# A change to a kernel

A Trainium2 kernel in raw Bass. Each change is traced through the code before it is run; then its result is given, and at the end why.

## The inputs

The reference program's inputs, by name, type and shape:

~~~text
x: float32 [16, 64, 128]
ctx_512: float32 [16, 64, 64]
itok_BxS2xS_0_7: int32 [16, 64, 64]
L0_xattn_proj_in: float32 [8, 256, 128]
L0_xattn_proj_out: float32 [8, 128, 256]
L0_ffn_w_gate: int32 [384, 128]
L0_ffn_w_up: int32 [384, 128]
L0_ffn_w_down: int32 [128, 384]
~~~

## The kernel

This version passes the check below.

~~~python
import concourse.bass as bass
from concourse import mybir
from contextlib import ExitStack
def xattn_ffn_program(
    nc: bass.Bass,
    x_tok: bass.AP,
    x_feat: bass.AP,
    ctx_kt: bass.AP,
    ids_kt: bass.AP,
    w_experts: bass.AP,
    w_ffn: bass.AP,
    out_feat: bass.AP,
):
    f32 = mybir.dt.float32
    f32r = mybir.dt.float32r
    i32 = mybir.dt.int32
    ALU = mybir.AluOpType
    ACT = mybir.ActivationFunctionType
    P = 128
    E = w_experts.shape[1]
    T = x_feat.shape[1]
    N = 512
    Q = N // 2
    HALVES = T // N
    TILES = T // P
    TPH = N // P
    STEPS = HALVES * E
    CH = w_experts.shape[2] // 2 // P
    M = STEPS * CH
    HR = 4
    LAG = 3
    MR = 3
    FC = w_ffn.shape[1] // 3 // P
    QUARTERS = T // Q
    K = QUARTERS * FC
    HI_BY_DVE = (K - 1,)
    BY_POOL = (0, 1, 2, 3, 4, 5, 7, 9)
    GROUPS = [range(0, 2), range(2, TPH), range(TPH, TILES), range(TILES, TILES + TPH),
              range(TILES + TPH, TILES + TPH + 2), range(TILES + TPH + 2, 2 * TILES)]
    BEHIND = 3
    OTHER_BANK = (1, 5)
    BY_DVE = [2, 2, 0, 0, 2, 0]
    ROUTING_AT = 5
    WARM = 9
    EPS = 1e-5
    SCALE = 1.0 / 127.0
    with ExitStack() as ctx:
        def sb(name, shape, dt=f32):
            return ctx.enter_context(nc.sbuf_tensor(name, shape, dt))
        def bank(name):
            return ctx.enter_context(nc.psum_tensor(name, [P, N], f32))
        def sem(name):
            return ctx.enter_context(nc.semaphore(name))
        xt = sb("xt", [P, TILES, P])
        acc = sb("acc", [P, T])
        cw = sb("cw", [P, T])
        ids = sb("ids", [P, T], i32)
        we = sb("we", [P, E, 2 * CH * P])
        wf = sb("wf", [P, 3 * FC * P], i32)
        ident = sb("ident", [P, P])
        ones = sb("ones", [P, P], f32r)
        zero = sb("zero", [P, N], f32r)
        neg_half = sb("neg_half", [P, TPH])
        table = sb("table", [P, 1])
        stats = sb("stats", [P, 2 * TILES, 6])
        mv = sb("mv", [P, 2 * TILES, 2])
        veps = sb("veps", [P, 2 * TILES])
        rstd = sb("rstd", [P, 2 * TILES])
        shift = sb("shift", [P, 2 * TILES])
        xn = sb("xn", [P, 2 * TILES, P])
        nh = sb("nh", [P, 2 * T], f32r)
        nl = sb("nl", [P, 2 * T], f32r)
        weh = sb("weh", [P, E, 2 * CH * P], f32r)
        wel = sb("wel", [P, E, 2 * CH * P], f32r)
        wff = sb("wff", [P, 3 * FC * P])
        wfh = sb("wfh", [P, 3 * FC * P], f32r)
        wfl = sb("wfl", [P, 3 * FC * P], f32r)
        chl = sb("chl", [P, T], f32r)
        msk = sb("msk", [P, MR, N], f32r)
        gbc = sb("gbc", [P, 2, N])
        gated = sb("gated", [P, 2, N])
        hh = sb("hh", [P, HR, N], f32r)
        hl = sb("hl", [P, HR, N], f32r)
        sg = sb("sg", [P, HR, Q])
        prod = sb("prod", [P, HR, Q])
        fh = sb("fh", [P, K, Q], f32r)
        fl = sb("fl", [P, K, Q], f32r)
        res = sb("res", [P, T])
        hid = [bank(f"hid{i}") for i in range(HR)]
        outp = [bank(f"outp{i}") for i in range(2)]
        gate_ps = bank("gate_ps")
        tr_ps = bank("tr_ps")
        x0_in = [sem(f"x0_in{i}") for i in range(2)]
        x1_in = sem("x1_in")
        cw_in = [sem(f"cw_in{h}") for h in range(HALVES)]
        ids_in = [sem(f"ids_in{h}") for h in range(HALVES)]
        we_in = [sem(f"we_in{e}") for e in range(E)]
        wf_in = sem("wf_in")
        acc_in = sem("acc_in")
        zero_ready = sem("zero_ready")
        zeroed = sem("zeroed")
        ones_ready = sem("ones_ready")
        ident_ready = sem("ident_ready")
        stats_ready = sem("stats_ready")
        aggr_ready = sem("aggr_ready")
        veps_ready = sem("veps_ready")
        rstd_ready = sem("rstd_ready")
        shift_ready = sem("shift_ready")
        y_turned = sem("y_turned")
        n_turned = sem("n_turned")
        norm_ready = sem("norm_ready")
        norm_act_ready = sem("norm_act_ready")
        nh_ready = sem("nh_ready")
        nl_ready = sem("nl_ready")
        w_float = sem("w_float")
        w_hi = sem("w_hi")
        w_lo = sem("w_lo")
        chi_ready = sem("chi_ready")
        chl_ready = sem("chl_ready")
        mask_ready = sem("mask_ready")
        gate_done = sem("gate_done")
        gbc_ready = sem("gbc_ready")
        hid_done = sem("hid_done")
        hh_ready = sem("hh_ready")
        hl_ready = sem("hl_ready")
        out_done = sem("out_done")
        gated_ready = sem("gated_ready")
        acc_done = sem("acc_done")
        acc_last = sem("acc_last")
        up_done = sem("up_done")
        sg_ready = sem("sg_ready")
        prod_ready = sem("prod_ready")
        fh_ready = sem("fh_ready")
        fl_pool_ready = sem("fl_pool_ready")
        fl_ready = sem("fl_ready")
        down_done = sem("down_done")
        res_ready = sem("res_ready")
        stored = sem("stored")
        block = ctx.enter_context(nc.Block())
        def half(t, h):
            return t[:, h * N:(h + 1) * N]
        def quarter(t, q):
            return t[:, q * Q:(q + 1) * Q]
        def group_cols(g):
            return slice(GROUPS[g].start * P, GROUPS[g].stop * P)
        def group_bank(g):
            return gate_ps if g in OTHER_BANK else tr_ps
        def turned_tile(g, i):
            b = i - GROUPS[g].start
            return group_bank(g)[:, b * P:(b + 1) * P]
        def ffn_block(b):
            return slice(b * FC * P, (b + 1) * FC * P)
        def lo_taken(engine, k):
            by_pool = sum(1 for j in BY_POOL if j <= k)
            if k in BY_POOL:
                engine.wait_ge(fl_pool_ready, by_pool)
            else:
                engine.wait_ge(fl_ready, k + 1 - by_pool)
        @block.sync
        def _(sp):
            def load_weights_of_choices(h):
                sp.dma_start(half(cw, h), half(ctx_kt, h)).then_inc(cw_in[h], 16)
            def load_choices(h):
                sp.dma_start(half(ids, h), half(ids_kt, h)).then_inc(ids_in[h], 16)
            def load_expert(e):
                sp.dma_start(we[:, e, :], w_experts[:, e, :]).then_inc(we_in[e], 16)
            for i in range(2):
                sp.dma_start(xt[:, 2 * i:2 * i + 2, :], x_tok[:, 2 * i:2 * i + 2, :]).then_inc(x0_in[i], 16)
            load_expert(0)
            load_expert(1)
            load_weights_of_choices(0)
            load_expert(2)
            load_choices(0)
            sp.dma_start(xt[:, TPH:TILES, :], x_tok[:, TPH:TILES, :]).then_inc(x1_in, 16)
            load_expert(3)
            sp.dma_start(acc[:, :], x_feat).then_inc(acc_in, 16)
            for e in range(4, E):
                load_expert(e)
            load_weights_of_choices(1)
            load_choices(1)
            sp.dma_start(wf[:, :], w_ffn).then_inc(wf_in, 16)
            for q in range(QUARTERS):
                sp.wait_ge(res_ready, q + 1)
                sp.dma_start(quarter(out_feat, q), quarter(res, q)).then_inc(stored, 16)
            sp.wait_ge(stored, 16 * QUARTERS)
        @block.gpsimd
        def _(pool):
            def lo_expert(e):
                pool.wait_ge(w_hi, e + 1)
                for parts in ((0, 1), (1, 2)) if e < 2 else ((0, 2),):
                    c = slice(parts[0] * CH * P, parts[1] * CH * P)
                    nc.gpsimd.tensor_tensor(wel[:, e, c], we[:, e, c], weh[:, e, c].bitcast(f32),
                                            ALU.subtract).then_inc(w_lo, parts[1] - parts[0])
            def lo_routing(h):
                pool.wait_ge(acc_done, ROUTING_AT + 1)
                pool.wait_ge(chi_ready, h + 1)
                low = half(chl, h)[P // 2:P, :]
                nc.gpsimd.tensor_tensor(low, half(cw, h)[P // 2:P, :], low.bitcast(f32),
                                        ALU.subtract).then_inc(chl_ready, 1)
            def lo_ffn(b):
                pool.wait_ge(w_float, b + 1)
                pool.wait_ge(w_hi, E + b + 1)
                c = ffn_block(b)
                nc.gpsimd.tensor_tensor(wfl[:, c], wff[:, c], wfh[:, c].bitcast(f32),
                                        ALU.subtract).then_inc(w_lo, 1)
            def reciprocal_root(g):
                pool.wait_ge(veps_ready, g + 1)
                r = slice(GROUPS[g].start, GROUPS[g].stop)
                nc.gpsimd.tensor_tensor(rstd[:, r], veps[:, r], neg_half[:, 0:len(GROUPS[g])],
                                        ALU.pow).then_inc(rstd_ready, 1)
            def accumulate(n, c=slice(0, N)):
                if n == 0:
                    pool.wait_ge(acc_in, 16)
                else:
                    pool.wait_ge(acc_done, n)
                if n == ROUTING_AT + 1:
                    pool.wait_ge(chl_ready, HALVES)
                pool.wait_ge(gated_ready, n + 1)
                a = half(acc, n // E)[:, c]
                nc.gpsimd.tensor_tensor(a, a, gated[:, n % 2, c], ALU.add).then_inc(acc_done, 1)
            def lo_prod(k):
                pool.wait_ge(fh_ready, k + 1)
                nc.gpsimd.tensor_tensor(fl[:, k, :], prod[:, k % HR, :], fh[:, k, :].bitcast(f32),
                                        ALU.subtract).then_inc(fl_pool_ready, 1)
            nc.gpsimd.memset(zero[:, :].bitcast(f32), 0.0).then_inc(zero_ready, 1)
            nc.gpsimd.memset(ident[:, :], 0.0).then_inc(zeroed, 1)
            nc.gpsimd.memset(neg_half[:, :], -0.5).then_inc(zeroed, 1)
            nc.gpsimd.memset(ones[:, :].bitcast(f32), 1.0).then_inc(ones_ready, 1)
            pool.wait_ge(zeroed, 2)
            nc.gpsimd.affine_select(out=ident[:, :], in_=ident[:, :], compare_op=ALU.not_equal, fill=1.0,
                                    base=0, pattern=[[-1, P]], channel_multiplier=1).then_inc(ident_ready, 1)
            reciprocal_root(0)
            reciprocal_root(1)
            for e in range(3):
                lo_expert(e)
            for n in range(STEPS - 1):
                if n == 0:
                    lo_expert(3)
                    lo_expert(4)
                    reciprocal_root(2)
                elif n + 4 < E:
                    lo_expert(n + 4)
                if E + 3 <= n < E + 6:
                    lo_ffn(n - E - 3)
                accumulate(n, slice(0, N) if n < STEPS - 2 else slice(Q, N))
                if n == ROUTING_AT:
                    lo_routing(1)
                if n == E:
                    reciprocal_root(3)
            reciprocal_root(4)
            reciprocal_root(5)
            for k in BY_POOL:
                lo_prod(k)
        @block.scalar
        def _(act):
            def hi_expert(e):
                act.wait_ge(we_in[e], 16)
                nc.scalar.activation(weh[:, e, :], we[:, e, :], ACT.Copy).then_inc(w_hi, 1)
            def float_ffn(b):
                act.wait_ge(wf_in, 16)
                c = ffn_block(b)
                nc.scalar.activation(wff[:, c], wf[:, c], ACT.Copy).then_inc(w_float, 1)
            def hi_ffn(b):
                act.wait_ge(wf_in, 16)
                c = ffn_block(b)
                nc.scalar.activation(wfh[:, c], wf[:, c], ACT.Copy).then_inc(w_hi, 1)
            def hi_routing(h):
                act.wait_ge(cw_in[h], 16)
                nc.scalar.activation(half(chl, h), half(cw, h), ACT.Copy).then_inc(chi_ready, 1)
            def normalise(g, j):
                act.wait_ge(shift_ready, g + 1)
                act.wait_ge(rstd_ready, g + 1)
                i = GROUPS[g][j]
                src = xt[:, i, :] if i < TILES else turned_tile(g, i)
                nc.scalar.activation(xn[:, i, :], src, ACT.Identity, bias=shift[:, i:i + 1],
                                     scale=rstd[:, i:i + 1]).then_inc(norm_act_ready, 1)
            def hi_norm(g):
                act.wait_ge(n_turned, g + 1)
                c = group_cols(g)
                nc.scalar.activation(nh[:, c], group_bank(g)[:, 0:c.stop - c.start],
                                     ACT.Copy).then_inc(nh_ready, 1)
            def gate_copy(n):
                act.wait_ge(gate_done, n + 1)
                if n >= 2:
                    act.wait_ge(gated_ready, n - 1)
                nc.scalar.activation(gbc[:, n % 2, :], gate_ps[:, :], ACT.Copy).then_inc(gbc_ready, 1)
            def hi_hidden(m):
                act.wait_ge(hid_done, m + 1)
                if m >= HR:
                    act.wait_ge(out_done, m - HR + 1)
                nc.scalar.activation(hh[:, m % HR, :], hid[m % HR][:, :], ACT.Relu).then_inc(hh_ready, 1)
            def silu(k):
                act.wait_ge(up_done, k + 1)
                if k >= HR:
                    act.wait_ge(prod_ready, k - HR + 1)
                nc.scalar.activation(sg[:, k % HR, :], hid[k % HR][:, 0:Q], ACT.Silu,
                                     scale=SCALE).then_inc(sg_ready, 1)
            def hi_prod(k):
                act.wait_ge(prod_ready, k + 1)
                nc.scalar.activation(fh[:, k, :], prod[:, k % HR, :], ACT.Copy).then_inc(fh_ready, 1)
            act.wait_ge(ones_ready, 1)
            nc.scalar.activation(table[:, :], ones[:, 0:1].bitcast(f32), ACT.Silu)
            hi_expert(0)
            hi_expert(1)
            hi_norm(0)
            hi_norm(1)
            hi_expert(2)
            for m in range(M):
                n = m // CH
                if m == 13:
                    hi_norm(2)
                if m == 30:
                    hi_norm(3)
                hi_hidden(m)
                if 8 <= m < 8 + TPH:
                    normalise(2, m - 8)
                if 25 <= m < 25 + TPH:
                    normalise(3, m - 25)
                if m % CH:
                    if n >= 1:
                        gate_copy(n - 1)
                    if E - 1 <= n < E + 2:
                        float_ffn(n + 1 - E)
                    if n == 0:
                        hi_expert(3)
                else:
                    if 1 <= n and n + 3 < E:
                        hi_expert(n + 3)
                    if n == ROUTING_AT:
                        hi_routing(1)
                    if E <= n < E + 3:
                        hi_ffn(n - E)
            gate_copy(STEPS - 1)
            silu(0)
            silu(1)
            hi_prod(0)
            silu(2)
            hi_prod(1)
            silu(3)
            normalise(5, 0)
            normalise(5, 1)
            hi_norm(4)
            silu(4)
            hi_prod(2)
            hi_norm(5)
            silu(5)
            hi_prod(3)
            hi_prod(4)
            hi_prod(5)
            silu(6)
            for k in range(7, K):
                silu(k)
                if k - 1 not in HI_BY_DVE:
                    hi_prod(k - 1)
        @block.vector
        def _(dve):
            def layernorm_stats(g, part=None):
                if g >= BEHIND:
                    dve.wait_ge(y_turned, g - BEHIND + 1)
                else:
                    dve.wait_ge((*x0_in, x1_in)[g], 16)
                tiles = GROUPS[g] if part is None else GROUPS[g][2 * part:2 * part + 2]
                for i in tiles:
                    src = xt[:, i, :] if i < TILES else turned_tile(g, i)
                    nc.vector.bn_stats(stats[:, i, :], src).then_inc(stats_ready, 1)
                for i in tiles:
                    dve.wait_ge(stats_ready, i + 1)
                    nc.vector.bn_aggr(mv[:, i, :], stats[:, i, :]).then_inc(aggr_ready, 1)
                if part == 0:
                    return
                dve.wait_ge(aggr_ready, GROUPS[g].stop)
                r = slice(GROUPS[g].start, GROUPS[g].stop)
                nc.vector.tensor_scalar(veps[:, r], mv[:, r, 1], EPS, None, ALU.add).then_inc(veps_ready, 1)
            def normalise(g):
                dve.wait_ge(rstd_ready, g + 1)
                r = slice(GROUPS[g].start, GROUPS[g].stop)
                nc.vector.scalar_tensor_tensor(out=shift[:, r], in0=mv[:, r, 0], scalar=-1.0, in1=rstd[:, r],
                                               op0=ALU.mult, op1=ALU.mult).then_inc(shift_ready, 1)
                for i in GROUPS[g][:BY_DVE[g]]:
                    src = xt[:, i, :] if i < TILES else turned_tile(g, i)
                    nc.vector.tensor_scalar(xn[:, i, :], src, mv[:, i, 0:1], rstd[:, i:i + 1],
                                            ALU.subtract, ALU.mult).then_inc(norm_ready, 1)
            def lo_norm(g):
                dve.wait_ge(nh_ready, g + 1)
                c = group_cols(g)
                nc.vector.tensor_tensor(nl[:, c], group_bank(g)[:, 0:c.stop - c.start], nh[:, c].bitcast(f32),
                                        ALU.subtract).then_inc(nl_ready, 1)
            def split_routing(h):
                dve.wait_ge(cw_in[h], 16)
                nc.vector.tensor_copy(half(chl, h), half(cw, h)).then_inc(chi_ready, 1)
                dve.wait_ge(chi_ready, h + 1)
                low = half(chl, h)[P // 2:P, :]
                nc.vector.tensor_tensor(low, half(cw, h)[P // 2:P, :], low.bitcast(f32),
                                        ALU.subtract).then_inc(chl_ready, 1)
            def mask(n):
                h = n // E
                if n % E == 0:
                    dve.wait_ge(ids_in[h], 16)
                    dve.wait_ge(chl_ready, h + 1)
                if n >= MR:
                    dve.wait_ge(gate_done, n - MR + 1)
                nc.vector.scalar_tensor_tensor(out=msk[:, n % MR, :], in0=half(ids, h), scalar=float(n % E),
                                               in1=half(chl, h).bitcast(f32),
                                               op0=ALU.is_equal, op1=ALU.mult).then_inc(mask_ready, 1)
            def lo_hidden(m):
                dve.wait_ge(hh_ready, m + 1)
                nc.vector.scalar_tensor_tensor(out=hl[:, m % HR, :], in0=hid[m % HR][:, :], scalar=0.0,
                                               in1=hh[:, m % HR, :].bitcast(f32),
                                               op0=ALU.max, op1=ALU.subtract).then_inc(hl_ready, 1)
            def apply_gate(n, c=slice(0, N)):
                dve.wait_ge(out_done, CH * (n + 1))
                dve.wait_ge(gbc_ready, n + 1)
                if n >= 2:
                    dve.wait_ge(acc_done, n - 1)
                nc.vector.tensor_tensor(gated[:, n % 2, c], outp[n % 2][:, c], gbc[:, n % 2, c],
                                        ALU.mult).then_inc(gated_ready, 1)
            def accumulate(n, c):
                a = half(acc, n // E)[:, c]
                nc.vector.tensor_tensor(a, a, gated[:, n % 2, c], ALU.add).then_inc(acc_last, 1)
            def multiply(k):
                dve.wait_ge(sg_ready, k + 1)
                if k >= HR:
                    lo_taken(dve, k - HR)
                nc.vector.tensor_tensor(prod[:, k % HR, :], hid[k % HR][:, Q:N], sg[:, k % HR, :],
                                        ALU.mult).then_inc(prod_ready, 1)
            def lo_prod(k):
                if k in HI_BY_DVE:
                    dve.wait_ge(prod_ready, k + 1)
                    nc.vector.tensor_copy(fh[:, k, :], prod[:, k % HR, :]).then_inc(fh_ready, 1)
                dve.wait_ge(fh_ready, k + 1)
                nc.vector.tensor_tensor(fl[:, k, :], prod[:, k % HR, :], fh[:, k, :].bitcast(f32),
                                        ALU.subtract).then_inc(fl_ready, 1)
            def finish(q):
                dve.wait_ge(down_done, FC * (q + 1))
                nc.vector.scalar_tensor_tensor(out=quarter(res, q), in0=outp[q % 2][:, 0:Q],
                                               scalar=SCALE * SCALE, in1=quarter(acc, q),
                                               op0=ALU.mult, op1=ALU.add).then_inc(res_ready, 1)
            left, right = slice(0, Q), slice(Q, N)
            layernorm_stats(0)
            layernorm_stats(1)
            normalise(0)
            normalise(1)
            lo_norm(0)
            lo_norm(1)
            split_routing(0)
            for m in range(M):
                if m in (4, 5):
                    layernorm_stats(2, m - 4)
                if m == 7:
                    normalise(2)
                if m == 14:
                    lo_norm(2)
                if m in (22, 23):
                    layernorm_stats(3, m - 22)
                if m == 25:
                    normalise(3)
                if m == 31:
                    lo_norm(3)
                lo_hidden(m)
                if m % CH == 0:
                    mask(m // CH)
                    if m > LAG:
                        apply_gate((m - LAG) // CH)
            apply_gate(STEPS - 2)
            dve.wait_ge(acc_done, STEPS - 2)
            dve.wait_ge(gated_ready, STEPS - 1)
            accumulate(STEPS - 2, left)
            apply_gate(STEPS - 1, left)
            dve.wait_ge(acc_last, 1)
            dve.wait_ge(gated_ready, STEPS)
            accumulate(STEPS - 1, left)
            apply_gate(STEPS - 1, right)
            dve.wait_ge(acc_done, STEPS - 1)
            dve.wait_ge(gated_ready, STEPS + 1)
            accumulate(STEPS - 1, right)
            layernorm_stats(4)
            multiply(0)
            layernorm_stats(5)
            multiply(1)
            normalise(4)
            normalise(5)
            multiply(2)
            multiply(3)
            lo_norm(4)
            multiply(4)
            multiply(5)
            lo_norm(5)
            multiply(6)
            for k in range(7, K):
                multiply(k)
                if k - 1 not in BY_POOL:
                    lo_prod(k - 1)
                if k in (9, 10):
                    finish(k - 9)
            lo_prod(K - 1)
            finish(2)
            finish(3)
        @block.tensor
        def _(pe):
            def warm_up():
                pe.wait_ge(zero_ready, 1)
                for _ in range(WARM):
                    nc.tensor.matmul(outp[1][:, :], zero[:, 0:P], zero[:, :], start=True, stop=True)
            def turn_norm(g):
                if g == 0:
                    pe.wait_ge(ident_ready, 1)
                elif g == 2:
                    pe.wait_ge(nl_ready, 1)
                if BY_DVE[g]:
                    pe.wait_ge(norm_ready, sum(BY_DVE[:g + 1]))
                if BY_DVE[g] < len(GROUPS[g]):
                    pe.wait_ge(norm_act_ready, GROUPS[g].stop - sum(BY_DVE[:g + 1]))
                for i in GROUPS[g]:
                    last = nc.tensor.transpose(turned_tile(g, i), xn[:, i, :], ident[:, :])
                last.then_inc(n_turned, 1)
            def turn_y(g):
                if g in OTHER_BANK:
                    pe.wait_ge(gbc_ready, STEPS)
                else:
                    pe.wait_ge(nl_ready, g)
                if g == BEHIND:
                    pe.wait_ge(acc_done, E)
                else:
                    pe.wait_ge(acc_last, g - BEHIND + 1)
                for i in GROUPS[g]:
                    c = (i - TILES) * P
                    last = nc.tensor.transpose(turned_tile(g, i), acc[:, c:c + P], ident[:, :])
                last.then_inc(y_turned, 1)
            def gate(n):
                if n == 0:
                    pe.wait_ge(ones_ready, 1)
                    pe.wait_ge(nl_ready, 2)
                else:
                    pe.wait_ge(gbc_ready, n)
                pe.wait_ge(mask_ready, n + 1)
                nc.tensor.matmul(gate_ps[:, :], ones[:, :], msk[:, n % MR, :],
                                 start=True, stop=True).then_inc(gate_done, 1)
            def by_hi(dst, wh, wl, xh, start=True):
                nc.tensor.matmul(dst, wh, xh, start=start, stop=False)
                nc.tensor.matmul(dst, wl, xh, start=False, stop=False)
            def by_lo(dst, wh, xl, stop=True):
                return nc.tensor.matmul(dst, wh, xl, start=False, stop=stop)
            def first_products_by_quarters():
                pe.wait_ge(w_lo, 1)
                for q in range(2):
                    pe.wait_ge(nh_ready, q + 1)
                    for m in range(CH):
                        w = slice(m * P, (m + 1) * P)
                        by_hi(quarter(hid[m], q), weh[:, 0, w], wel[:, 0, w], quarter(nh, q))
                        if m == 0:
                            pe.wait_ge(nl_ready, q + 1)
                        last = by_lo(quarter(hid[m], q), weh[:, 0, w], quarter(nl, q))
                        if q == 1:
                            last.then_inc(hid_done, 1)
            def first_product(m):
                n, c = m // CH, m % CH
                h, e = n // E, n % E
                if c == 0 and h == 0:
                    pe.wait_ge(w_lo, 2 * e + 1)
                if c == 0 and e == 0:
                    pe.wait_ge(nh_ready, BEHIND)
                if m >= HR:
                    pe.wait_ge(hl_ready, m - HR + 1)
                w = slice(c * P, (c + 1) * P)
                by_hi(hid[m % HR][:, :], weh[:, e, w], wel[:, e, w], half(nh, h))
                if c == 0 and e == 0:
                    pe.wait_ge(nl_ready, BEHIND)
                by_lo(hid[m % HR][:, :], weh[:, e, w], half(nl, h)).then_inc(hid_done, 1)
            def second_product(m):
                n, c = m // CH, m % CH
                e = n % E
                if c == 0 and n < E:
                    pe.wait_ge(w_lo, 2 * e + 2)
                if c == 0 and n >= 2:
                    pe.wait_ge(gated_ready, n - 1)
                pe.wait_ge(hh_ready, m + 1)
                w = slice((CH + c) * P, (CH + c + 1) * P)
                by_hi(outp[n % 2][:, :], weh[:, e, w], wel[:, e, w], hh[:, m % HR, :], start=(c == 0))
                pe.wait_ge(hl_ready, m + 1)
                by_lo(outp[n % 2][:, :], weh[:, e, w], hl[:, m % HR, :],
                      stop=(c == CH - 1)).then_inc(out_done, 1)
            def gate_up(k):
                q, c = k // FC, k % FC
                if k == 0:
                    pe.wait_ge(w_lo, 2 * E + 3)
                if k < HR:
                    pe.wait_ge(hl_ready, M - HR + k + 1)
                else:
                    pe.wait_ge(prod_ready, k - HR + 1)
                if c == 0:
                    pe.wait_ge(nh_ready, BEHIND + max(1, q))
                    pe.wait_ge(nl_ready, BEHIND + max(1, q))
                xh, xl = (quarter(t, QUARTERS + q) for t in (nh, nl))
                for b in range(2):
                    w = slice((b * FC + c) * P, (b * FC + c + 1) * P)
                    dst = quarter(hid[k % HR], b)
                    by_hi(dst, wfh[:, w], wfl[:, w], xh)
                    last = by_lo(dst, wfh[:, w], xl)
                last.then_inc(up_done, 1)
            def down(k):
                q, c = k // FC, k % FC
                if c == 0:
                    if q == 0:
                        pe.wait_ge(gated_ready, STEPS - 1)
                    elif q == 1:
                        pe.wait_ge(gated_ready, STEPS + 1)
                    else:
                        pe.wait_ge(res_ready, q - 1)
                w = slice((2 * FC + c) * P, (2 * FC + c + 1) * P)
                dst = outp[q % 2][:, 0:Q]
                pe.wait_ge(fh_ready, k + 1)
                by_hi(dst, wfh[:, w], wfl[:, w], fh[:, k, :], start=(c == 0))
                lo_taken(pe, k)
                by_lo(dst, wfh[:, w], fl[:, k, :], stop=(c == FC - 1)).then_inc(down_done, 1)
            warm_up()
            turn_norm(0)
            turn_norm(1)
            first_products_by_quarters()
            for m in range(CH, M + LAG):
                if m == 13:
                    turn_norm(2)
                if m == 22:
                    turn_y(3)
                if m == 30:
                    turn_norm(3)
                if m < M:
                    first_product(m)
                if m >= LAG:
                    second_product(m - LAG)
                if m % CH and m > CH and m < M:
                    gate(m // CH - 1)
                if m == M:
                    gate(STEPS - 1)
            gate_up(0)
            gate_up(1)
            turn_y(4)
            gate_up(2)
            turn_y(5)
            gate_up(3)
            gate_up(4)
            gate_up(5)
            down(0)
            turn_norm(4)
            turn_norm(5)
            down(1)
            gate_up(6)
            down(2)
            gate_up(7)
            gate_up(8)
            down(3)
            down(4)
            down(5)
            for k in range(9, K):
                gate_up(k)
            for k in range(6, K):
                down(k)
def kernel(x, ctx_512, itok_BxS2xS_0_7, L0_xattn_proj_in, L0_xattn_proj_out,
           L0_ffn_w_gate, L0_ffn_w_up, L0_ffn_w_down):
    import numpy as np
    import concourse.bacc as bacc
    from concourse import mybir
    from concourse.bass_utils import run_bass_kernel_spmd
    P = 128
    x = np.asarray(x)
    B, S, D = x.shape
    T = B * S
    win, wout = np.asarray(L0_xattn_proj_in), np.asarray(L0_xattn_proj_out)
    E, HID, _ = win.shape
    CH = HID // P
    rows = x.reshape(T, D)
    w_experts = np.concatenate(
        [win.transpose(2, 0, 1), wout.reshape(E, D, CH, P).transpose(3, 0, 2, 1).reshape(P, E, CH * D)], axis=2)
    down = np.asarray(L0_ffn_w_down).T
    w_ffn = np.concatenate(
        [np.asarray(L0_ffn_w_gate).T, np.asarray(L0_ffn_w_up).T,
         down.reshape(-1, P, D).transpose(1, 0, 2).reshape(P, -1)], axis=1)
    def choices_first(a):
        a = np.asarray(a).transpose(1, 0, 2).reshape(-1, T)
        return np.concatenate([a, a], axis=0)
    arrays = {
        "x_tok": rows.reshape(T // P, P, D).transpose(1, 0, 2),
        "x_feat": rows.T,
        "ctx_kt": choices_first(ctx_512),
        "ids_kt": choices_first(itok_BxS2xS_0_7),
        "w_experts": w_experts,
        "w_ffn": w_ffn,
    }
    arrays = {k: np.ascontiguousarray(v) for k, v in arrays.items()}
    nc = bacc.Bacc("TRN2", target_bir_lowering=False, num_devices=1)
    ins = [nc.dram_tensor(k, v.shape, mybir.dt.from_np(v.dtype), kind="ExternalInput").ap()
           for k, v in arrays.items()]
    out = nc.dram_tensor("out_feat", (D, T), mybir.dt.float32, kind="ExternalOutput").ap()
    xattn_ffn_program(nc, *ins, out)
    r = run_bass_kernel_spmd(nc, [arrays], core_ids=[0])
    return np.ascontiguousarray(r.results[0]["out_feat"].T).reshape(B, S, D)
~~~

## The check

Each version is built for the chip and then run in the instruction-level simulator with its race detector on. The run must end, and the outputs must be finite and agree with the reference within bounds. A version can fail by a data race, a semaphore race, a deadlock, NaN or inf, wrong values, a read of memory that it has not written, or a refusal by the build. The simulator fills memory that was never written with NaN and refuses most reads of bytes that still belong to an earlier tile.

## Change 1, to the kernel above

~~~diff
--- before.py
+++ after.py
@@ -29,6 +29,7 @@
     M = STEPS * CH
     HR = 4
     LAG = 3
+    PR = 6
     MR = 3
     FC = w_ffn.shape[1] // 3 // P
     QUARTERS = T // Q
@@ -39,7 +40,7 @@
               range(TILES + TPH, TILES + TPH + 2), range(TILES + TPH + 2, 2 * TILES)]
     BEHIND = 3
     OTHER_BANK = (1, 5)
-    BY_DVE = [2, 2, 0, 0, 2, 0]
+    BY_DVE = [2, 2, 0, 0, 0, 0]
     ROUTING_AT = 5
     WARM = 9
     EPS = 1e-5
@@ -82,7 +83,7 @@
         hh = sb("hh", [P, HR, N], f32r)
         hl = sb("hl", [P, HR, N], f32r)
         sg = sb("sg", [P, HR, Q])
-        prod = sb("prod", [P, HR, Q])
+        prod = sb("prod", [P, PR, Q])
         fh = sb("fh", [P, K, Q], f32r)
         fl = sb("fl", [P, K, Q], f32r)
         res = sb("res", [P, T])
@@ -134,7 +135,9 @@
         fl_pool_ready = sem("fl_pool_ready")
         fl_ready = sem("fl_ready")
         down_done = sem("down_done")
+        sum_scaled = sem("sum_scaled")
         res_ready = sem("res_ready")
+        res_last = sem("res_last")
         stored = sem("stored")
         block = ctx.enter_context(nc.Block())
         def half(t, h):
@@ -180,7 +183,10 @@
             load_choices(1)
             sp.dma_start(wf[:, :], w_ffn).then_inc(wf_in, 16)
             for q in range(QUARTERS):
-                sp.wait_ge(res_ready, q + 1)
+                if q < QUARTERS - 1:
+                    sp.wait_ge(res_ready, q + 1)
+                else:
+                    sp.wait_ge(res_last, 1)
                 sp.dma_start(quarter(out_feat, q), quarter(res, q)).then_inc(stored, 16)
             sp.wait_ge(stored, 16 * QUARTERS)
         @block.gpsimd
@@ -222,6 +228,10 @@
                 pool.wait_ge(fh_ready, k + 1)
                 nc.gpsimd.tensor_tensor(fl[:, k, :], prod[:, k % HR, :], fh[:, k, :].bitcast(f32),
                                         ALU.subtract).then_inc(fl_pool_ready, 1)
+            def add_rest(q):
+                pool.wait_ge(sum_scaled, q + 1)
+                nc.gpsimd.tensor_tensor(quarter(res, q), quarter(res, q), quarter(acc, q),
+                                        ALU.add).then_inc(res_ready, 1)
             nc.gpsimd.memset(zero[:, :].bitcast(f32), 0.0).then_inc(zero_ready, 1)
             nc.gpsimd.memset(ident[:, :], 0.0).then_inc(zeroed, 1)
             nc.gpsimd.memset(neg_half[:, :], -0.5).then_inc(zeroed, 1)
@@ -251,6 +261,9 @@
             reciprocal_root(5)
             for k in BY_POOL:
                 lo_prod(k)
+                if k in (7, 9):
+                    add_rest((k - 7) // 2)
+            add_rest(2)
         @block.scalar
         def _(act):
             def hi_expert(e):
@@ -298,6 +311,10 @@
             def hi_prod(k):
                 act.wait_ge(prod_ready, k + 1)
                 nc.scalar.activation(fh[:, k, :], prod[:, k % HR, :], ACT.Copy).then_inc(fh_ready, 1)
+            def scale_sum(q):
+                act.wait_ge(down_done, FC * (q + 1))
+                nc.scalar.activation(quarter(res, q), outp[q % 2][:, 0:Q], ACT.Copy,
+                                     scale=SCALE * SCALE).then_inc(sum_scaled, 1)
             act.wait_ge(ones_ready, 1)
             nc.scalar.activation(table[:, :], ones[:, 0:1].bitcast(f32), ACT.Silu)
             hi_expert(0)
@@ -336,22 +353,25 @@
             hi_prod(0)
             silu(2)
             hi_prod(1)
+            normalise(4, 0)
+            normalise(4, 1)
             silu(3)
+            hi_prod(2)
             normalise(5, 0)
             normalise(5, 1)
             hi_norm(4)
             silu(4)
-            hi_prod(2)
+            hi_prod(3)
             hi_norm(5)
             silu(5)
-            hi_prod(3)
             hi_prod(4)
-            hi_prod(5)
-            silu(6)
-            for k in range(7, K):
+            for k in range(6, K):
                 silu(k)
                 if k - 1 not in HI_BY_DVE:
                     hi_prod(k - 1)
+                if k in (8, 10):
+                    scale_sum((k - 8) // 2)
+            scale_sum(2)
         @block.vector
         def _(dve):
             def layernorm_stats(g, part=None):
@@ -419,8 +439,8 @@
                 nc.vector.tensor_tensor(a, a, gated[:, n % 2, c], ALU.add).then_inc(acc_last, 1)
             def multiply(k):
                 dve.wait_ge(sg_ready, k + 1)
-                if k >= HR:
-                    lo_taken(dve, k - HR)
+                if k >= PR:
+                    lo_taken(dve, k - PR)
                 nc.vector.tensor_tensor(prod[:, k % HR, :], hid[k % HR][:, Q:N], sg[:, k % HR, :],
                                         ALU.mult).then_inc(prod_ready, 1)
             def lo_prod(k):
@@ -434,7 +454,7 @@
                 dve.wait_ge(down_done, FC * (q + 1))
                 nc.vector.scalar_tensor_tensor(out=quarter(res, q), in0=outp[q % 2][:, 0:Q],
                                                scalar=SCALE * SCALE, in1=quarter(acc, q),
-                                               op0=ALU.mult, op1=ALU.add).then_inc(res_ready, 1)
+                                               op0=ALU.mult, op1=ALU.add).then_inc(res_last, 1)
             left, right = slice(0, Q), slice(Q, N)
             layernorm_stats(0)
             layernorm_stats(1)
@@ -466,35 +486,32 @@
             dve.wait_ge(gated_ready, STEPS - 1)
             accumulate(STEPS - 2, left)
             apply_gate(STEPS - 1, left)
+            apply_gate(STEPS - 1, right)
             dve.wait_ge(acc_last, 1)
             dve.wait_ge(gated_ready, STEPS)
             accumulate(STEPS - 1, left)
-            apply_gate(STEPS - 1, right)
             dve.wait_ge(acc_done, STEPS - 1)
             dve.wait_ge(gated_ready, STEPS + 1)
             accumulate(STEPS - 1, right)
+            multiply(0)
             layernorm_stats(4)
-            multiply(0)
+            multiply(1)
             layernorm_stats(5)
-            multiply(1)
             normalise(4)
+            multiply(2)
             normalise(5)
-            multiply(2)
             multiply(3)
             lo_norm(4)
             multiply(4)
+            lo_norm(5)
             multiply(5)
-            lo_norm(5)
             multiply(6)
             for k in range(7, K):
                 multiply(k)
                 if k - 1 not in BY_POOL:
                     lo_prod(k - 1)
-                if k in (9, 10):
-                    finish(k - 9)
             lo_prod(K - 1)
-            finish(2)
-            finish(3)
+            finish(QUARTERS - 1)
         @block.tensor
         def _(pe):
             def warm_up():
@@ -605,7 +622,7 @@
                     elif q == 1:
                         pe.wait_ge(gated_ready, STEPS + 1)
                     else:
-                        pe.wait_ge(res_ready, q - 1)
+                        pe.wait_ge(sum_scaled, q - 1)
                 w = slice((2 * FC + c) * P, (2 * FC + c + 1) * P)
                 dst = outp[q % 2][:, 0:Q]
                 pe.wait_ge(fh_ready, k + 1)
@@ -633,26 +650,20 @@
                     gate(STEPS - 1)
             gate_up(0)
             gate_up(1)
+            gate_up(2)
             turn_y(4)
-            gate_up(2)
             turn_y(5)
             gate_up(3)
             gate_up(4)
             gate_up(5)
             down(0)
             turn_norm(4)
+            down(1)
             turn_norm(5)
-            down(1)
-            gate_up(6)
-            down(2)
-            gate_up(7)
-            gate_up(8)
-            down(3)
-            down(4)
-            down(5)
-            for k in range(9, K):
+            for k in range(6, K):
                 gate_up(k)
-            for k in range(6, K):
+                down(k - 4)
+            for k in range(K - 4, K):
                 down(k)
 def kernel(x, ctx_512, itok_BxS2xS_0_7, L0_xattn_proj_in, L0_xattn_proj_out,
            L0_ffn_w_gate, L0_ffn_w_up, L0_ffn_w_down):
~~~

### Trace

1. Hunks in order.
- `PR = 6` is added.
- `BY_DVE[4]` goes from 2 to 0.
- `prod` grows from 4 to 6 slots.
- Semaphores `sum_scaled` and `res_last` are added.
- The sync queue waits `res_last` for the last quarter.
- GpSimd gains `add_rest` on `res`, `acc` and `res_ready`.
- ScalarE gains `scale_sum` on `outp` and `res`, takes `normalise(4, ...)`, and its tail is reordered.
- `multiply` now calls `lo_taken(dve, k - PR)`.
- `finish` increments `res_last` and runs only for the last quarter.
- VectorE's tail is reordered.
- `down` waits `sum_scaled`.
- TensorE's tail is reordered.

2. Sizes. `itok_BxS2xS_0_7` suggests E = 8, and the constants fit T = 1024, STEPS = 16, CH = 2, M = 32, QUARTERS = 4, FC = 3 and K = 12. `BY_POOL` = 0..5, 7, 9, so VectorE does lo_prod for 6, 8, 10 and 11. The groups are 0..1, 2..3, 4..7, 8..11, 12..13 and 14..15.

3. Group 4 moves to ScalarE. `turn_norm(4)` waits `norm_act_ready` >= 14 - 4 = 10. ScalarE produces 4 (g=2), 4 (g=3) and 2 (g=4), which is 10. For g=5 the wait is 16 - 4 = 12, again matched. `normalise(4, j)` waits `shift_ready` 5 and `rstd_ready` 5, and the source bank `tr_ps` was last read by `layernorm_stats(4)`, ahead of the shift on VectorE. `turn_norm(4)` rewrites `tr_ps` only after those ten increments. The counts and the bank agree.

4. Can the early `apply_gate(15, right)` overwrite live `gated`? It writes slot 1, right half. Its wait is `acc_done` >= 14, so GpSimd's accumulate(13) is finished. `gated_ready` reaches 15, 16, 17 in one queue, and the waits for 16 and 17 are still valid. This closes on `dve.wait_ge(acc_done, n - 1)`.

5. Does the new tail deadlock?
- VectorE multiply(0) and multiply(1) need silu(0) and silu(1), which need only gate_up(0) and gate_up(1).
- `normalise(4, 0)` on ScalarE follows hi_prod(1). It needs VectorE's `normalise(4)`, which comes after multiply(1) and both stats.
- Stats(4) and stats(5) need `turn_y(4)` and `turn_y(5)`, placed after gate_up(2).
- hi_prod(2) needs multiply(2), whose silu(2) is already issued.
- `hi_norm(4)` needs `turn_norm(4)`, behind down(0), which needs fh 1 and `fl_pool_ready` 1; GpSimd gives that after both reciprocal roots.
- `hi_norm(5)` needs down(1), which needs `fl_pool_ready` 2.
- Later, gate_up(k) waits `prod_ready` k-3, and down(k-4) needs products four behind.
No cycle appears.

6. New result path.
- scale_sum(0), at k = 8, waits `down_done` 3, which down(2) reaches after gate_up(6).
- scale_sum(1), at k = 10, waits 6, reached by down(5) after gate_up(9).
- down(6) waits `sum_scaled` 1 before it rewrites `outp[0]`, and down(9) waits 2 before `outp[1]`.
- add_rest reads `res` after `sum_scaled`.
- `acc` was finished by VectorE before `turn_y(5)`, so long before any down of those quarters.
- All its operands are in SBUF, which GpSimd can reach.
- The output DMAs wait `res_ready` 1..3 from GpSimd and `res_last` 1 from VectorE, so each semaphore has a single writer.
Nothing wrong here.

7. The `prod` ring. The tile has `PR` = 6 slots, and the wait in `multiply` is `if k >= PR: lo_taken(dve, k - PR)`. The write, however, is still `prod[:, k % HR, :]`, and the readers too use `k % HR`. The real reuse distance is therefore 4, while the wait covers distance 6. Question: does another chain order the old readers before each overwrite?

8. k = 4, slot 0. Old readers are hi_prod(0) on ScalarE and lo_prod(0) on GpSimd. multiply(4) has no `lo_taken`. It stands behind lo_norm(4), which waits `nh_ready` 5, hence hi_norm(4), hence `turn_norm(4)`, issued on TensorE after down(0). down(0) itself waited `fl_pool_ready` >= 1. So lo_prod(0) is complete, by this roundabout path. hi_prod(0) completes before `fh_ready` 1, which lo_prod(0) awaited. Ordered.

9. k = 5, slot 1. multiply(5) is behind lo_norm(5), which needs hi_norm(5), `turn_norm(5)` and then down(1), which waited `fl_pool_ready` >= 2. lo_prod(1) is complete. Ordered as well.

10. k = 6, slot 2. The old GpSimd reader is lo_prod(2), reading `prod[:, k % HR, :]` with k = 2 and raising `fl_pool_ready` to 3.
- multiply(6) waits `lo_taken(dve, 0)`, which is `fl_pool_ready` >= 1, and `sg_ready` >= 7.
- silu(6) waits `up_done` 7 and `prod_ready` 3.
- gate_up(6) is issued after `turn_norm(5)`, so behind `fl_pool_ready` 2, and it waits `prod_ready` 3.
- down(2), the first TensorE wait for 3, comes after gate_up(6) in `gate_up(k)` then `down(k - 4)`.
- On ScalarE, hi_prod(2) is ahead of silu(6), which only allows lo_prod(2) to start; it does not show that it ended.
- scale_sum(0), which would carry that order, comes at k = 8.
No chain reaches multiply(6) from lo_prod(2). The VectorE write of slot 2 and the GpSimd read of slot 2 are unordered. The Trainium overview states that engines run in parallel and synchronise only through semaphores.

11. Other trips. multiply(7), slot 3, waits for 2; gate_up(7) follows down(2), giving 3, but lo_prod(3) needs 4: unordered. multiply(8), slot 0: gate_up(8) follows down(3), giving 4, and lo_prod(4) needs 5: unordered. The gap repeats by design of the loop, not at one isolated trip.

12. Weighing. Waits, counts, banks and the result path hold. The mismatch of `k - PR` against `k % HR` leaves a write-after-read hazard first at k = 6, lacking any semaphore order on every schedule. Values might still come out right if GpSimd keeps pace, but the race detector is forecast to report unordered accesses to `prod`.

Verdict before the run: it fails with a data race (chance of passing: 4 in 100).

### Result

The version failed with a data race.

~~~text
RaceCondition: Single-core race (core 0)
WRITE(prod) without proper synchronization with prior op READ(prod) which is Pool instruction #48, but this WRITE is only synchronized with Pool instructions through #47.
Prior Instruction I-181 :  PL TensorTensor wait:S[fh_ready]>=3 out=[dt.float32r@fl_set+512:[[3072, 128], [1, 256]]] in=[dt.float32@prod_set+512:[[1536, 128], [1, 256]], dt.float32@fh_set+512:[[3072, 128], [1, 256]]] op=AluOpType.subtract  update:S[fl_pool_ready]++1
Current Instruction I-766 : DVE TensorTensor wait:S[fl_pool_ready]>=1 out=[dt.float32@prod_set+512:[[1536, 128], [1, 256]]] in=[dt.float32@hid2_set+256:[[512, 128], [1, 256]], dt.float32@sg_set+512:[[1024, 128], [1, 256]]] op=AluOpType.mult  update:S[prod_ready]++1
~~~

## Trying a fix

Steps 7 and 10 found this fault. Pool's I-181 is `lo_prod(2)` and DVE's I-766 is `multiply(6)`: both address `prod_set+512`, while the wait asks only `fl_pool_ready` >= 1. All five `prod` indices must use `PR`, matching that wait and the enlarged tile.

~~~diff
--- before.py
+++ after.py
@@ -227,5 +227,5 @@
             def lo_prod(k):
                 pool.wait_ge(fh_ready, k + 1)
-                nc.gpsimd.tensor_tensor(fl[:, k, :], prod[:, k % HR, :], fh[:, k, :].bitcast(f32),
+                nc.gpsimd.tensor_tensor(fl[:, k, :], prod[:, k % PR, :], fh[:, k, :].bitcast(f32),
                                         ALU.subtract).then_inc(fl_pool_ready, 1)
             def add_rest(q):
@@ -311,5 +311,5 @@
             def hi_prod(k):
                 act.wait_ge(prod_ready, k + 1)
-                nc.scalar.activation(fh[:, k, :], prod[:, k % HR, :], ACT.Copy).then_inc(fh_ready, 1)
+                nc.scalar.activation(fh[:, k, :], prod[:, k % PR, :], ACT.Copy).then_inc(fh_ready, 1)
             def scale_sum(q):
                 act.wait_ge(down_done, FC * (q + 1))
@@ -442,12 +442,12 @@
                 if k >= PR:
                     lo_taken(dve, k - PR)
-                nc.vector.tensor_tensor(prod[:, k % HR, :], hid[k % HR][:, Q:N], sg[:, k % HR, :],
+                nc.vector.tensor_tensor(prod[:, k % PR, :], hid[k % HR][:, Q:N], sg[:, k % HR, :],
                                         ALU.mult).then_inc(prod_ready, 1)
             def lo_prod(k):
                 if k in HI_BY_DVE:
                     dve.wait_ge(prod_ready, k + 1)
-                    nc.vector.tensor_copy(fh[:, k, :], prod[:, k % HR, :]).then_inc(fh_ready, 1)
+                    nc.vector.tensor_copy(fh[:, k, :], prod[:, k % PR, :]).then_inc(fh_ready, 1)
                 dve.wait_ge(fh_ready, k + 1)
-                nc.vector.tensor_tensor(fl[:, k, :], prod[:, k % HR, :], fh[:, k, :].bitcast(f32),
+                nc.vector.tensor_tensor(fl[:, k, :], prod[:, k % PR, :], fh[:, k, :].bitcast(f32),
                                         ALU.subtract).then_inc(fl_ready, 1)
             def finish(q):
~~~

Each overwrite of `prod` now comes six products later, and `lo_taken(dve, k - PR)` waits for the last reader of that same slot; for k = 6 to 11 the counts are 1 to 6, all from GpSimd. `hid` and `sg` keep four slots with their own `prod_ready` waits. No wait or allocation changes, so no new deadlock or space cost arises. The remaining risk is a fault in the new result path that the race hid, and its counts appear to hold. Chance of passing: 93 in 100.

The patched version passed the check.

The run confirms that all five indices on `PR` cure the fault: the ring really has six slots, and `lo_taken(dve, k - PR)` names the last reader of the slot. It tested the five together, so none is proven alone, and the patched version was not run on a chip. Nothing of the change is given up. Restoring `k - HR` in `multiply` would also order the pair, at the cost of the deeper ring.

## Why change 1 failed

The deciding rule, from the message and the code, is that a slot's writer must be ordered after its last reader. Before the change the modulus and the wait distance were both `HR`, so each product waited for the one that last held its slot. The Trainium skill's architecture overview says engines synchronise only through semaphores, so a chip could subtract from an overwritten product; not run.

The trace in hindsight. The forecast of a race was right, and step 10 traced the very pair.

Step 6 is false where it says "`acc` was finished by VectorE before `turn_y(5)`": for quarters 0 and 1 the last writer of `acc` is GpSimd's `accumulate(7)`, and `add_rest` for those quarters runs on GpSimd too. VectorE finishes only the second half.

Step 2 guessed E and T. The message's row lengths, 1536 for `prod` and 3072 for `fh`, confirm six slots and K = 12, not E or T. The failing run stopped at the race and left step 5's deadlock check open. The patched version keeps the same queue orders and waits and ran to its end, which bears that check out, and step 6's counts for the result path with it.

To carry over. When a change deepens a ring buffer, check that every reader and writer uses the same modulus, that the modulus is no larger than the number of allocated slots, and that the distance in the reuse wait is no larger than the modulus. A wait relaxed to the new depth over the old modulus no longer orders the last reader, and the overwrite is safe only where another chain does, as at k = 4 and 5 here.
